# A change to a kernel

A Trainium2 kernel in Tile for eight cores. Each change is traced through the code before it is run; then its result is given, and at the end why.

## The inputs

From the reference program:

~~~python
kernel_name = 'mk_early_fusion_d1_tok_img1024_r4_4831ce'
~~~

The reference program's inputs, by name, type and shape, before any split over the cores:

~~~text
x: bfloat16 [16, 3, 96, 96]
txt: bfloat16 [16, 32, 256]
L0_tok_cls_token: bfloat16 [1, 1, 256]
L0_tok_cls_pos_embedding: bfloat16 [1, 1, 256]
L0_tok_ln1_g: bfloat16 [768]
L0_tok_ln1_b: bfloat16 [768]
L0_tok_W: bfloat16 [768, 256]
L0_tok_bias: bfloat16 [256]
L0_tok_ln2_g: bfloat16 [256]
L0_tok_ln2_b: bfloat16 [256]
L0_attn_wq: bfloat16 [256, 256]
L0_attn_wk: bfloat16 [256, 256]
L0_attn_wv: bfloat16 [256, 256]
L0_ffn_shared_up: bfloat16 [1, 256, 1024]
L0_ffn_shared_down: bfloat16 [1, 1024, 256]
L0_ffn_routed_up: bfloat16 [8, 256, 1024]
L0_ffn_routed_down: bfloat16 [8, 1024, 256]
L0_ffn_router_w: bfloat16 [256, 8]
~~~

## The kernel

This version passes the check below.

~~~python
import numpy as np
import ml_dtypes
from concourse import mybir
from concourse.libnrt import PhysicalAddress
from concourse.replica_groups import get_dma_mask_from_physical, logical_to_physical_core_id
BF = mybir.dt.bfloat16
F32 = mybir.dt.float32
F16 = mybir.dt.float16
ALU = mybir.AluOpType
ACT = mybir.ActivationFunctionType
AX = mybir.AxisListType
EPS = 1e-5
NP_, NT = 72, 66
NTOK = NP_ + NT
def input_shard_spec():
    s = ("core_a", "core_b", "hbm")
    return {"x": (s, None, None, None), "txt": (s, None, None)}
def _consts():
    bf = ml_dtypes.bfloat16
    ppos = np.tile(np.arange(1, 37), 2)
    tpos = np.concatenate([np.tile(np.arange(37, 69), 2), [0, 0]])
    pos = np.concatenate([ppos, tpos]).astype(np.float32)
    i = np.arange(128, dtype=np.float32)
    theta = np.power(np.float32(10000.0), -2.0 * (i - 1.0) / 256).astype(np.float32)
    ang = (pos[:, None] * theta[None, :]).astype(np.float32)
    cos, sin = np.cos(ang).T, np.sin(ang).T
    rope = (np.stack([cos, sin, -sin], 1) / 4.0).reshape(128, 414)
    yy, xx = np.meshgrid(np.arange(6), np.arange(6), indexing="ij")
    omega = np.arange(64, dtype=np.float32) / np.float32(63)
    omega = (1.0 / np.power(np.float32(10000.0), omega)).astype(np.float32)
    y = yy.reshape(-1)[:, None].astype(np.float32) * omega[None]
    x = xx.reshape(-1)[:, None].astype(np.float32) * omega[None]
    pe = np.concatenate([np.sin(x), np.cos(x), np.sin(y), np.cos(y)], 1).astype(np.float32)
    pe2 = np.concatenate([pe, pe], 0)
    pb = np.repeat([0, 1], 36)
    tb = np.concatenate([np.repeat([0, 1], 32), [0, 1]])
    bat = np.concatenate([pb, tb])
    cbb = np.zeros((72, 276), np.float32)
    for r in range(72):
        cbb[r, pb[r] * 69 + ppos[r]] = 1
    for r in range(66):
        cbb[r, 138 + tb[r] * 69 + tpos[r]] = 1
    return rope.astype(np.float16), pe2, cbb.astype(bf)
def kernel(tc, ins, outs):
    nc = tc.nc
    out = outs[0]
    rope_c, pe_c, cbb_c = _consts()
    rope_d = nc.inline_tensor(rope_c, name="ropec")
    pe_d = nc.inline_tensor(pe_c, name="pec")
    cbb_d = nc.inline_tensor(cbb_c, name="cbbc")
    V, S, G, T = nc.vector, nc.scalar, nc.gpsimd, nc.tensor
    with tc.sbuf_pool(name="sb", bufs=1) as sb, tc.sbuf_pool(name="hid", bufs=5) as hp, \
            tc.psum_pool(name="ps", bufs=5) as ps, tc.psum_pool(name="pacc", bufs=1) as pacc:
        def bank(name, dt=F32):
            return ps.tile([128, 512 if dt == F32 else 1024], dt, name=name, tag="bank")
        with tc.manual_schedule():
            S.preload_act_table_set("abs_reciprocal_sqrt_and_small")
            xs = sb.tile([48, 2, 6, 96], BF, name="xs")
            wsb = sb.tile([49, 16, 256], BF, name="wsb")
            idb = sb.tile([128, 128], BF, name="idb")
            msk = sb.tile([48, 16, 3], BF, name="msk")
            cbb = sb.tile([72, 276], BF, name="cbb")
            cf = sb.tile([128, 414], F16, name="cf")
            pe = sb.tile([NP_, 256], F32, name="pe")
            gst = sb.tile([48, 2, 48], BF, name="gst")
            tin = sb.tile([NT, 256], BF, name="tin")
            tps = sb.tile([NT, 256], BF, name="tps")
            wq = sb.tile([128, 2, 256], BF, name="wq")
            wk = sb.tile([128, 2, 256], BF, name="wk")
            wv = sb.tile([128, 2, 256], BF, name="wv")
            g2 = sb.tile([NP_, 256], BF, name="g2")
            b2 = sb.tile([NP_, 256], BF, name="b2")
            rwb = sb.tile([128, 2, 8], BF, name="rwb")
            lrow = sb.tile([98, 72], F16, name="lrow")
            x = ins["x"]
            wview = ins["L0_tok_W"].rearrange("(ph pw c) d -> c ph pw d", ph=16, pw=16, c=3)
            def ldx(e, b, c):
                e.dma_start(out=xs[c * 16:c * 16 + 16, b], in_=x[b, c].rearrange("(hp ph) w -> ph hp w", ph=16))
            def ldw(e, c):
                e.dma_start(out=wsb[c * 16:c * 16 + 16], in_=wview[c])
            SP = nc.sync
            def row1(ap):
                return ap.rearrange("(a d) -> a d", a=1)
            dum = sb.tile([128, 512], BF, name="dum")
            V.memset(dum[:], 0.0)
            def ldgb(e, k, nm):
                e.dma_start(out=gst[:, k], in_=ins[nm].rearrange("(a p f) -> a p f", a=1, p=16).to_broadcast([3, 16, 48]))
            ldgb(SP, 0, "L0_tok_ln1_g")
            V.memset(msk[:], 0.0)
            V.memset(msk[0:16, :, 0], 1.0)
            V.memset(msk[0:32, :, 1], 1.0)
            V.memset(msk[0:16, :, 1], 0.0)
            V.memset(msk[32:48, :, 2], 1.0)
            ldx(G, 1, 2)
            ldx(G, 1, 1)
            ldw(G, 2)
            ldgb(G, 1, "L0_tok_ln1_b")
            G.dma_start(out=wsb[48:49, 15, :], in_=row1(ins["L0_tok_bias"]))
            for b, c in ((0, 0), (0, 1), (0, 2), (1, 0)):
                ldx(SP, b, c)
            ldw(SP, 0)
            ldw(SP, 1)
            SP.dma_start(out=tin[0:64], in_=ins["txt"].rearrange("b t d -> (b t) d"))
            G.dma_start(out=tin[64:66], in_=ins["L0_tok_cls_token"].rearrange("a b d -> (a b) d").to_broadcast([2, 256]))
            G.dma_start(out=tps[64:66], in_=ins["L0_tok_cls_pos_embedding"].rearrange("a b d -> (a b) d").to_broadcast([2, 256]))
            G.dma_start(out=b2[:], in_=row1(ins["L0_tok_ln2_b"]).to_broadcast([NP_, 256]))
            G.dma_start(out=pe[:], in_=pe_d[:])
            G.memset(idb[:], 0.0)
            G.affine_select(out=idb[:], in_=idb[:], compare_op=ALU.not_equal, fill=1.0, base=0, pattern=[[-1, 128]], channel_multiplier=1)
            G.memset(lrow[:], 0.0)
            G.tensor_copy(out=lrow[0:72], in_=idb[0:72, 0:72])
            SP.dma_start(out=wq[:], in_=ins["L0_attn_wq"].rearrange("(p r) i -> p r i", r=2))
            SP.dma_start(out=wk[:], in_=ins["L0_attn_wk"].rearrange("(p r) i -> p r i", r=2))
            ups, dns = [], []
            srcs = [(ins["L0_ffn_shared_up"], ins["L0_ffn_shared_down"], 0)]
            srcs += [(ins["L0_ffn_routed_up"], ins["L0_ffn_routed_down"], e) for e in range(8)]
            for i in range(9):
                ups.append(sb.tile([128, 2, 1024], BF, name=f"u{i}"))
                dns.append(sb.tile([128, 8, 256], BF, name=f"d{i}"))
            def ldu(i):
                SP.dma_start(out=ups[i][:], in_=srcs[i][0][srcs[i][2]].rearrange("(c p) f -> p c f", p=128))
            def ldd(i):
                SP.dma_start(out=dns[i][:], in_=srcs[i][1][srcs[i][2]].rearrange("(p c) d -> p c d" if i else "(c p) d -> p c d", c=8))
            SP.dma_start(out=g2[:], in_=row1(ins["L0_tok_ln2_g"]).to_broadcast([NP_, 256]))
            SP.dma_start(out=wv[:], in_=ins["L0_attn_wv"].rearrange("(r p) i -> p r i", r=2))
            ldu(0)
            SP.dma_start(out=cf[:], in_=rope_d[:])
            SP.dma_start(out=cbb[:], in_=cbb_d[:])
            ldu(1)
            for i in range(2, 8):
                ldu(i)
                ldd(i - 2)
            ldd(6)
            ldu(8)
            ldd(7)
            for c0 in (0, 4):
                SP.dma_start(out=dns[8][:, c0:c0 + 4], in_=srcs[8][1][7].rearrange("(p c) d -> p c d", c=8)[:, c0:c0 + 4])
            ones = sb.tile([128, 98], BF, name="ones")
            V.memset(ones[:], 1.0)
            onef = sb.tile([98, 1], F32, name="onef")
            V.memset(onef[:], 1.0)
            eps_t = sb.tile([128, 1], F32, name="eps_t")
            V.memset(eps_t[:], EPS)
            mab = sb.tile([98, 2], F32, name="mab")
            V.memset(mab[96:98, 0:1], 0.0)
            V.memset(mab[96:97, 0:1], -1.0 / 768)
            V.memset(mab[96:98, 1:2], 1.0)
            V.memset(mab[96:97, 1:2], 0.0)
            xg = sb.tile([49, 16, 98], F16, name="xg")
            V.memset(xg[0:48, :, 72:96], 0.0)
            V.memset(xg[32:49, 15, :], 0.0)
            V.memset(xg[32:49, 15, 97:98], 1.0)
            y = [pacc.tile([128, 512], F32, name=f"y{dc}") for dc in range(2)]
            pfin = pacc.tile([128, 512], F32, name="pfin")
            def warm(k, src=None, n=128):
                a = dum if src is None else src
                for _ in range(k):
                    T.matmul(pfin[:, 0:n], lhsT=a[:, 0:128], rhs=a[:, 0:n], start=True, stop=True)
            warm(6, None, 512)
            pgb = y[1]
            gbs = sb.tile([48, 16], BF, name="gbs")
            xv = xs[:].rearrange("p b h (w q) -> p (b h w) q", q=16)
            xsq = sb.tile([48, 72, 16], BF, name="xsq")
            pst = bank("pst")
            ps2 = bank("ps2")
            R = slice(96, 98)
            h = {}
            h["T"] = sb.tile([NT, 258], F16, name="hT")
            gsel = sb.tile([48, 2, 16, 3], BF, name="gsel")
            def sel_gb(k, dst):
                V.tensor_tensor(out=gsel[:, k], in0=gst[:, k].rearrange("p (w c) -> p w c", c=3), in1=msk[:], op=ALU.mult)
                with nc.allow_low_precision(reason="one of the three is not zero"):
                    V.tensor_reduce(out=dst, in_=gsel[:, k], axis=AX.X, op=ALU.add)
            row = sb.tile([98, 6, 72], F32, name="row")
            erow = sb.tile([98, 72], F32, name="erow")
            sel_gb(0, gbs[:])
            V.tensor_copy(out=xg[0:48, :, 96], in_=gbs[:])
            for b in range(2):
                bs = slice(b * 36, b * 36 + 36)
                V.tensor_tensor(out=xg[0:48, :, bs].rearrange("p q n -> p n q"), in0=xv[:, bs, :],
                                in1=gbs[:].unsqueeze(1).to_broadcast([48, 36, 16]), op=ALU.mult)
                S.activation(out=xsq[0:48, bs, :], in_=xv[:, bs, :], func=ACT.Square)
            def sums(dst, src, q0=0, q1=16):
                for q in range(q0, q1):
                    T.matmul(dst[R, 0:72], lhsT=ones[:48, 0:2], rhs=src[:, :, q], start=(q == 0), stop=(q == 15))
            warm(1, None, 512)
            warm(1, None, 256)
            sums(pst, xv)
            sums(ps2, xsq)
            S.activation(out=row[R, 1], in_=pst[R, 0:72], func=ACT.Square, scale=1.0 / 768)
            sel_gb(1, xg[0:48, :, 97])
            V.scalar_tensor_tensor(out=row[R, 2], in0=ps2[R, 0:72], scalar=1.0 / 768, in1=row[R, 1], op0=ALU.mult, op1=ALU.subtract)
            V.tensor_scalar(out=row[R, 0], in0=pst[R, 0:72], scalar1=mab[R, 0:1], scalar2=None, op0=ALU.mult)
            S.activation(out=row[R, 3], in_=row[R, 2], func=ACT.Abs_reciprocal_sqrt, bias=eps_t[R], scale=1.0)
            S.copy(out=h["T"][0:64, 0:256], in_=tin[0:64])
            cv = sb.tile([128, 385], BF, name="cv")
            G.memset(cv[:, 0:384], -1.0 / 256)
            G.memset(cv[:, 384:385], 1.0 / 256)
            G.tensor_scalar(out=cv[:, 128:256], in0=idb[:], scalar1=-1.0 / 256, scalar2=None, op0=ALU.add)
            badd = sb.tile([NP_, 256], F32, name="badd")
            G.tensor_tensor(out=badd[:], in0=b2[:], in1=pe[:], op=ALU.add)
            G.dma_start(out=rwb[:], in_=ins["L0_ffn_router_w"].rearrange("(c p) e -> p c e", p=128))
            idf = sb.tile([128, 128], F32, name="idf")
            G.tensor_copy(out=idf[:], in_=idb[:])
            rw = sb.tile([128, 2, 8], F32, name="rw")
            resb = sb.tile([69, 2, 256], F32, name="resb")
            h["P"] = sb.tile([NP_, 258], F16, name="hP")
            V.memset(h["T"][:, 256:257], 1.0)
            rope = cf[:, 0:414].rearrange("p (s n) -> p s n", s=3)
            rqk = sb.tile([128, 4, 2, 69], F16, name="rqk")
            vb_ = sb.tile([69, 2, 258], F16, name="vb_")
            V.memset(vb_[:, :, 257:258], 1.0)
            aTb = sb.tile([128, 2, 2, 69], F16, name="aTb")
            def bn(src, n, name):
                st = sb.tile([128, 6], F32, name="st_" + name)
                V.bn_stats(out=st[:n], in_=src)
                return st
            def ag(st, n, out_):
                V.bn_aggr(out=out_, in_=st[:n])
            def rst(n, name, var, bias=None, scale=1.0):
                r = sb.tile([128, 1], F32, name="rs_" + name)
                S.activation(out=r[:n], in_=var, func=ACT.Abs_reciprocal_sqrt,
                             bias=(eps_t[:n] if bias is None else bias), scale=scale)
                return r
            def tr_cen(pt, hx, n, rhs):
                for ic in range(2):
                    o = pt[:, ic * n:(ic + 1) * n]
                    T.matmul(o, lhsT=hx[:, ic * 128:(ic + 1) * 128], rhs=rhs, start=True, stop=False)
                    T.matmul(o, lhsT=hx[:, 257:258].to_broadcast([n, 128]), rhs=rhs, start=False, stop=True)
            def mm_qk(pq, n, cols, qk):
                w = wT["qk"[qk]]
                for s, r_ in enumerate((0, 1, 0)):
                    o = (qk * 3 + s) * n
                    for ic in range(2):
                        T.matmul(pq[:, o:o + n], lhsT=w[:, ic, r_, :], rhs=cols(ic), start=(ic == 0), stop=(ic == 1))
            def rope_mul(pq, n, tab, nm_, step):
                pqv = pq[:, 0:6 * n].rearrange("p (k s m) -> p k s m", k=2, s=3)
                t = sb.tile([128, 2, 2, n], F16, name=f"t{step}{nm_}")
                if step == 0:
                    V.tensor_tensor(out=t[:], in0=pqv[:, :, 0:2], op=ALU.mult,
                                    in1=tab[:, 0, :].unsqueeze(1).unsqueeze(1).to_broadcast([128, 2, 2, n]))
                else:
                    V.tensor_tensor(out=t[:], in0=pqv[:, :, 1:3], op=ALU.mult,
                                    in1=tab[:, 1:3, :].unsqueeze(1).to_broadcast([128, 2, 2, n]))
                return t[:].rearrange("p k s n -> p (k s) n")
            ptw, wT = {}, {}
            def tr_w(nm, w):
                ptw[nm] = bank("pt" + nm, BF)
                for ic in range(2):
                    for r in range(2):
                        T.transpose(ptw[nm][:, (ic * 2 + r) * 128:(ic * 2 + r + 1) * 128], w[:, r, ic * 128:(ic + 1) * 128], idb)
            def cp_w(nm):
                wT[nm] = sb.tile([128, 2, 2, 128], BF, name="wT" + nm)
                S.copy(out=wT[nm][:].rearrange("p a b c -> p (a b c)"), in_=ptw[nm][:, 0:512])
            ecol = sb.tile([72, 1], F32, name="ecol")
            pA = [bank("pA"), y[0]]
            kq = lambda q: 49 if q == 15 else 48
            for c in range(2):
                for q in range(16):
                    T.matmul(pA[c][:98, 0:128], lhsT=xg[0:kq(q), q, :], rhs=wsb[0:kq(q), q, c * 128:c * 128 + 128], start=(q == 0), stop=(q == 15))
            V.tensor_scalar(out=erow[R], in0=row[R, 2], scalar1=EPS, scalar2=EPS, op0=ALU.add, op1=ALU.mult)
            V.tensor_tensor(out=h["T"][64:66, 0:256], in0=tin[64:66], in1=tps[64:66], op=ALU.add)
            V.scalar_tensor_tensor(out=row[R, 4], in0=row[R, 2], scalar=EPS, in1=row[R, 3], op0=ALU.add, op1=ALU.mult)
            V.scalar_tensor_tensor(out=lrow[R], in0=row[R, 4], scalar=mab[R, 1:2], in1=row[R, 0], op0=ALU.mult, op1=ALU.add)
            mvT = sb.tile([NT, 2], F32, name="mvT")
            ag(bn(h["T"][:, 0:256], NT, "aT"), NT, mvT[:])
            uc = sb.tile([98, 256], F16, name="uc")
            for c in range(2):
                S.copy(out=uc[:, c * 128:c * 128 + 128], in_=pA[c][:98, 0:128])
            rsT = rst(NT, "aT", mvT[:, 1:2])
            pU = bank("pU")
            def ln2_half(c):
                T.matmul(pU[:72, c * 128:c * 128 + 128], lhsT=lrow[:], rhs=uc[:, c * 128:c * 128 + 128], start=True, stop=True)
            ln2_half(0)
            V.tensor_scalar(out=h["T"][:, 257:258], in0=mvT[:, 0:1], scalar1=-1.0, scalar2=None, op0=ALU.mult)
            tr_w("q", wq)
            tr_w("k", wk)
            ln2_half(1)
            T.matmul(pgb[:72, 256:257], lhsT=erow[96:97, :], rhs=onef[96:97, :], start=True, stop=True)
            yy = pU[:72, 0:256]
            dgT = sb.tile([NT, NT], F16, name="dgT")
            V.tensor_scalar(out=dgT[:], in0=idb[:NT, :NT], scalar1=rsT[:NT], scalar2=None, op0=ALU.mult)
            st2 = bn(yy, 72, "p2")
            V.tensor_copy(out=ecol[:], in_=pgb[:72, 256:257])
            cp_w("q")
            patT = bank("patT")
            tr_cen(patT, h["T"], NT, dgT[:])
            cp_w("k")
            mv2 = sb.tile([72, 2], F32, name="mv2")
            ag(st2, 72, mv2[:])
            rs2 = rst(72, "p2", mv2[:, 1:2], ecol[:])
            aTt = sb.tile([128, 2, NT], F16, name="aTt")
            S.copy(out=aTt[:].rearrange("p c n -> p (c n)"), in_=patT[:, 0:2 * NT])
            zz = sb.tile([NP_, 256], F32, name="zz")
            V.scalar_tensor_tensor(out=zz[:], in0=yy, scalar=mv2[:, 0:1], in1=g2[:], op0=ALU.subtract, op1=ALU.mult)
            pwv = bank("pwv")
            for ic in range(2):
                for r in range(2):
                    T.matmul(pwv[:, ic * 256:(ic + 1) * 256], lhsT=wv[:, r, ic * 128:(ic + 1) * 128],
                             rhs=cv[:, 128 - r * 128:384 - r * 128], start=(r == 0), stop=(r == 1))
            for ic in range(2):
                for r in range(2):
                    T.matmul(pgb[:, 300 + ic:301 + ic], lhsT=wv[:, r, ic * 128:(ic + 1) * 128], rhs=cv[:, 384:385],
                             start=(r == 0), stop=(r == 1))
            wvT = sb.tile([128, 2, 257], F16, name="wvT")
            S.copy(out=wvT[:, :, 0:256], in_=pwv[:, 0:512].rearrange("p (c n) -> p c n", c=2))
            S.copy(out=wvT[:, :, 256], in_=pgb[:, 300:302])
            smP = sb.tile([72, 4], F32, name="smP")
            pqT = bank("pqT")
            for qk in range(2):
                mm_qk(pqT, NT, lambda ic: aTt[:, ic, :], qk)
            V.scalar_tensor_tensor(out=h["P"][:, 0:256], in0=zz[:], scalar=rs2[:NP_], in1=badd[:], op0=ALU.mult, op1=ALU.add,
                                   accum_out=smP[:, 0:1])
            warm(2, None, 512)
            G.tensor_copy(out=aTb[:, :, :, 37:69], in_=aTt[:, :, 0:64].rearrange("p c (b t) -> p c b t", b=2))
            G.tensor_copy(out=aTb[:, :, :, 0], in_=aTt[:, :, 64:66])
            V.tensor_scalar(out=h["P"][:, 257:258], in0=smP[:, 0:1], scalar1=-1.0 / 256, scalar2=None, op0=ALU.mult)
            V.scalar_tensor_tensor(out=smP[:, 2:3], in0=smP[:, 0:1], scalar=1.0 / 65536, in1=smP[:, 0:1], op0=ALU.mult, op1=ALU.mult)
            sqs = sb.tile([72, 256], BF, name="sqs")
            S.activation(out=sqs[:], in_=h["P"][:, 0:256], func=ACT.Square, accum_out=smP[:, 1:2])
            patP = bank("patP")
            tr_cen(patP, h["P"], 72, idb[:72, :72])
            t0 = rope_mul(pqT, NT, rope[:, :, 72:138], "T", 0)
            S.copy(out=aTb[:, :, :, 1:37], in_=patP[:, 0:144].rearrange("p (c b t) -> p c b t", c=2, b=2))
            V.scalar_tensor_tensor(out=smP[:, 3:4], in0=smP[:, 1:2], scalar=1.0 / 256, in1=smP[:, 2:3], op0=ALU.mult, op1=ALU.subtract)
            t1 = rope_mul(pqT, NT, rope[:, :, 72:138], "T", 1)
            S.activation(out=h["P"][:, 256:257], in_=smP[:, 3:4], func=ACT.Abs_reciprocal_sqrt, bias=eps_t[:72], scale=1.0)
            S.preload_act_table_set("natural_log_exp_and_others")
            pqP = bank("pqP")
            prs = bank("prs")
            mm_qk(pqP, 72, lambda ic: aTb[:, ic, :, 1:37], 0)
            T.matmul(prs[:, 0:72], lhsT=h["P"][:, 256:257].to_broadcast([72, 128]), rhs=idb[:72, :72], start=True, stop=True)
            mm_qk(pqP, 72, lambda ic: aTb[:, ic, :, 1:37], 1)
            tab = sb.tile([128, 3, 72], F16, name="tab")
            V.tensor_tensor(out=tab[:], in0=rope[:, :, 0:72], in1=prs[:, 0:72].unsqueeze(1).to_broadcast([128, 3, 72]), op=ALU.mult)
            G.tensor_tensor(out=rqk[:, :, :, 37:69], in0=t0[:, :, 0:64].rearrange("p k (b t) -> p k b t", b=2),
                            in1=t1[:, :, 0:64].rearrange("p k (b t) -> p k b t", b=2), op=ALU.add)
            G.tensor_tensor(out=rqk[:, :, :, 0], in0=t0[:, :, 64:66], in1=t1[:, :, 64:66], op=ALU.add)
            G.tensor_copy(out=rw[:], in_=rwb[:])
            pqPv = pqP[:, 0:432].rearrange("p (k s m) -> p k s m", k=2, s=3)
            rp = sb.tile([128, 2, 2, 2, 2, 36], F16, name="rp")
            def rope_p(b, step):
                bs = slice(b * 36, b * 36 + 36)
                if step < 2:
                    tb_ = tab[:, 0:1, bs] if step == 0 else tab[:, 1:3, bs]
                    V.tensor_tensor(out=rp[:, b, step], in0=pqPv[:, :, step:step + 2, bs],
                                    in1=tb_.unsqueeze(1).to_broadcast([128, 2, 2, 36]), op=ALU.mult)
                else:
                    r_ = rp[:, b].rearrange("p z k s n -> p z (k s) n")
                    V.tensor_tensor(out=rqk[:, :, b, 1:37], in0=r_[:, 0], in1=r_[:, 1], op=ALU.add)
            for b, step in ((0, 0), (0, 1), (1, 0), (0, 2), (1, 1), (1, 2)):
                rope_p(b, step)
            hb = sb.tile([69, 2, 256], F32, name="hb")
            hm = sb.tile([69, 2, 2], F32, name="hm")
            for b in range(2):
                o = y[b][:69, 0:258]
                T.matmul(o, lhsT=cbb[:72, b * 69:b * 69 + 69], rhs=h["P"][:], start=True, stop=False)
                T.matmul(o, lhsT=cbb[:66, 138 + b * 69:207 + b * 69], rhs=h["T"][:], start=False, stop=True)
            pv = [bank("pv0"), bank("pv1")]
            for b in range(2):
                for ic in range(2):
                    T.matmul(pv[b][:69, 0:257], lhsT=aTb[:, ic, b, :], rhs=wvT[:, ic], start=(ic == 0), stop=(ic == 1))
            for b in range(2):
                S.copy(out=hm[:, b], in_=y[b][:69, 256:258])
            for b in range(2):
                S.activation(out=vb_[:, b, 0:257], in_=pv[b][:69, 0:257], func=ACT.Copy, scale=hm[:, b, 0:1])
            def center_h(b):
                if b == 0:
                    S.activation(out=hb[:, b], in_=y[b][:69, 0:256], func=ACT.Identity, bias=hm[:, b, 1:2], scale=1.0)
                else:
                    V.tensor_scalar(out=hb[:, b], in0=y[b][:69, 0:256], scalar1=hm[:, b, 1:2], scalar2=None, op0=ALU.add)
            pS, pT, nm, prT, ri, pO, h1, h1t, ph, rsb = ({} for _ in range(10))
            vr = sb.tile([69, 2, 2], F32, name="vr")
            sq0 = sb.tile([69, 256], BF, name="sq0")
            lnv = sb.tile([69, 2], F32, name="lnv")
            mean = sb.tile([69, 4], F32, name="mean")
            a2b = sb.tile([128, 2, NTOK], F16, name="a2b")
            def scores(b):
                pS[b] = bank(f"pS{b}")
                pT[b] = bank(f"pT{b}")
                for s in range(2):
                    T.matmul(pS[b][:69, 0:69], lhsT=rqk[:, s, b, :], rhs=rqk[:, 2 + s, b, :], start=(s == 0), stop=(s == 1))
                for s in range(2):
                    T.matmul(pT[b][:69, 0:69], lhsT=rqk[:, 2 + s, b, :], rhs=rqk[:, s, b, :], start=(s == 0), stop=False)
            def rmax(b):
                nm[b] = sb.tile([69, 1], BF, name=f"nm{b}")
                V.tensor_reduce(out=nm[b][:], in_=pS[b][:69, 0:69], axis=AX.X, op=ALU.max, negate=True)
            def sub_max(b):
                T.matmul(pT[b][:69, 0:69], lhsT=nm[b][:].to_broadcast([69, 69]), rhs=idb[:69, :69], start=False, stop=True)
            def expo(b):
                prT[b] = sb.tile([69, 69], F16, name=f"prT{b}")
                S.activation(out=prT[b][:], in_=pT[b][:69, 0:69], func=ACT.Exp)
            def attend(b):
                T.matmul(pS[b][:69, 100:101], lhsT=prT[b][:], rhs=vb_[:, b, 257:258], start=True, stop=True)
                pO[b] = bank(f"pO{b}")
                T.matmul(pO[b][:69, 0:257], lhsT=prT[b][:], rhs=vb_[:, b, 0:257], start=True, stop=True)
            def recip(b):
                ri[b] = sb.tile([69, 1], F32, name=f"ri{b}")
                if b == 0:
                    V.reciprocal(out=ri[b][:], in_=pS[b][:69, 100:101])
                else:
                    S.activation(out=lnv[:, 0:1], in_=pS[b][:69, 100:101], func=ACT.Ln)
                    S.activation(out=ri[b][:], in_=lnv[:, 0:1], func=ACT.Exp, scale=-1.0)
            def post_h(b):
                h1[b] = sb.tile([69, 256], F32, name=f"h1{b}")
                V.scalar_tensor_tensor(out=h1[b][:], in0=pO[b][:69, 0:256], scalar=ri[b][:], in1=hb[:, b], op0=ALU.mult, op1=ALU.add)
            def tr_h(b):
                ph[b] = bank(f"ph{b}")
                for ic in range(2):
                    T.transpose(ph[b][:, ic * 69:(ic + 1) * 69], h1[b][:, ic * 128:(ic + 1) * 128], idf[:69, :69])
            def cp_h(b):
                h1t[b] = sb.tile([128, 2, 69], F32, name=f"h1t{b}")
                V.tensor_copy(out=h1t[b][:].rearrange("p c t -> p (c t)"), in_=ph[b][:, 0:138])
            def rstd(b, var, scale):
                rsb[b] = sb.tile([69, 1], F16, name=f"rsb{b}")
                S.activation(out=lnv[:, b:b + 1], in_=var, func=ACT.Ln, bias=eps_t[:69], scale=scale)
                S.activation(out=rsb[b][:], in_=lnv[:, b:b + 1], func=ACT.Exp, scale=-0.5)
            def bc_rs(b):
                T.matmul(prb[:, b * 69:b * 69 + 69], lhsT=rsb[b][:].to_broadcast([69, 128]), rhs=idb[:69, :69], start=True, stop=True)
            def norm(b):
                V.tensor_tensor(out=a2b[:, :, b * 69:b * 69 + 69], in0=h1t[b][:],
                                in1=prb[:, b * 69:b * 69 + 69].unsqueeze(1).to_broadcast([128, 2, 69]), op=ALU.mult)
            def logits(b):
                for ic in range(2):
                    T.matmul(pl[:69, b * 8:b * 8 + 8], lhsT=h1t[b][:, ic, :], rhs=rw[:, ic, :], start=(ic == 0), stop=(ic == 1))
            scores(0)
            center_h(0)
            warm(1, None, 256)
            scores(1)
            rmax(0)
            sub_max(0)
            rmax(1)
            expo(0)
            warm(1, None, 256)
            sub_max(1)
            expo(1)
            center_h(1)
            attend(0)
            recip(0)
            attend(1)
            recip(1)
            warm(1, None, 256)
            post_h(0)
            warm(2, None, 512)
            tr_h(0)
            S.activation(out=sq0[:], in_=h1[0][:], func=ACT.Square, accum_out=vr[:, 0, 1:2])
            post_h(1)
            for b in range(2):
                V.tensor_tensor(out=mean[:, b:b + 1], in0=pO[b][:69, 256:257], in1=ri[b][:], op=ALU.mult)
            warm(1, None, 512)
            tr_h(1)
            rstd(0, vr[:, 0, 1:2], 1.0 / 256)
            st1 = bn(h1[1][:], 69, "b1")
            cp_h(0)
            ag(st1, 69, vr[:, 1, :])
            rstd(1, vr[:, 1, 1:2], 1.0)
            junk = sb.tile([128, 1], F32, name="junk")
            S.preload_act_table_set("gelu_and_others")
            pl = bank("pl")
            prb = bank("prb")
            bc_rs(0)
            warm(1, None, 512)
            logits(0)
            norm(0)
            cp_h(1)
            def residual():
                G.tensor_tensor(out=mean[:, 0:2], in0=mean[:, 0:2], in1=hm[:, :, 1], op=ALU.subtract)
                for b in range(2):
                    G.tensor_scalar(out=mean[:, 2 + b:3 + b], in0=rsb[b][:], scalar1=1.0, scalar2=None, op0=ALU.add)
                for b in range(2):
                    G.tensor_scalar(out=resb[:, b], in0=h1[b][:], scalar1=mean[:, 2 + b:3 + b], scalar2=mean[:, b:b + 1],
                                    op0=ALU.mult, op1=ALU.add)
            gat = sb.tile([69, 2, 8], F16, name="gat")
            def router():
                lg = pl[:69, 0:16].rearrange("p (g e) -> p g e", g=2)
                rhalf = sb.tile([69, 2], F32, name="rhalf")
                for b in range(2):
                    V.tensor_scalar(out=rhalf[:, b:b + 1], in0=rsb[b][:], scalar1=0.5, scalar2=None, op0=ALU.mult)
                m8 = sb.tile([69, 2, 8], F32, name="m8")
                for gi in range(2):
                    V.max(out=m8[:, gi, :], in_=lg[:, gi, :])
                wk_ = sb.tile([69, 6, 2, 8], F32, name="wk_")
                dl, th, mg, ex, rc = (wk_[:, i] for i in range(5))
                V.tensor_tensor(out=dl, in0=lg, in1=m8[:, :, 0:1].to_broadcast([69, 2, 8]), op=ALU.subtract)
                for gi in range(2):
                    S.activation(out=th[:, gi, :], in_=dl[:, gi, :], func=ACT.Tanh, scale=rhalf[:, gi:gi + 1])
                V.tensor_tensor(out=mg, in0=lg, in1=m8[:, :, 1:2].to_broadcast([69, 2, 8]), op=ALU.is_ge)
                V.tensor_scalar(out=rc, in0=th, scalar1=-1.0, scalar2=1.0, op0=ALU.mult, op1=ALU.add)
                V.reciprocal(out=rc, in_=rc)
                V.scalar_tensor_tensor(out=ex, in0=th, scalar=1.0, in1=rc, op0=ALU.add, op1=ALU.mult)
                es = sb.tile([69, 2], F32, name="es")
                V.tensor_reduce(out=es[:], in_=ex, axis=AX.X, op=ALU.add)
                V.tensor_tensor(out=ex, in0=ex, in1=mg, op=ALU.mult)
                V.reciprocal(out=es[:], in_=es[:])
                V.tensor_tensor(out=gat[:], in0=ex, in1=es[:].unsqueeze(2).to_broadcast([69, 2, 8]), op=ALU.mult)
            gb = sb.tile([128, 8, NTOK], F16, name="gb")
            def gate_bcast():
                for e0 in (0, 3, 6):
                    ne = min(3, 8 - e0)
                    pg = bank("pg")
                    for e in range(ne):
                        for b in range(2):
                            T.matmul(pg[:, e * NTOK + b * 69:e * NTOK + b * 69 + 69], lhsT=gat[:, b, e0 + e:e0 + e + 1].to_broadcast([69, 128]),
                                     rhs=idb[:69, :69], start=True, stop=True)
                    (S.copy if e0 == 3 else V.tensor_copy)(out=gb[:, e0:e0 + ne].rearrange("p a b -> p (a b)"), in_=pg[:, 0:ne * NTOK])
            hids = {}
            pb = {}
            def ucol(i, ic, f):
                return ups[i][:, ic, f * 128:(f + 1) * 128] if i == 0 else ups[i][:, ic, f:1024:8]
            def up_mm(f0, i, c0, c1, fs=(0, 1, 2)):
                for f in fs[:8 - f0]:
                    for ic in range(2):
                        T.matmul(pb[f0][:, f * NTOK + c0:f * NTOK + c1], lhsT=ucol(i, ic, f0 + f), rhs=a2b[:, ic, c0:c1],
                                 start=(ic == 0), stop=(ic == 1))
            def gelu(i, f0):
                nf = min(3, 8 - f0)
                S.activation(out=hids[i][:, f0:f0 + nf, :].rearrange("p a b -> p (a b)"), in_=pb[f0][:, 0:nf * NTOK], func=ACT.Gelu)
            def up(i):
                hids[i] = hp.tile([128, 8, NTOK], F16, name="hid")
                for f0 in (0, 3, 6):
                    pb[f0] = bank("pb")
                    up_mm(f0, i, 0, NTOK)
                    gelu(i, f0)
            def gate_mul(i):
                for f0 in (0, 3, 6):
                    nf = min(3, 8 - f0)
                    hv = hids[i][:, f0:f0 + nf, :]
                    V.tensor_tensor(out=hv, in0=hv, in1=gb[:, i - 1, :].unsqueeze(1).to_broadcast([128, nf, NTOK]), op=ALU.mult)
            yacc = {(0, 0): y[0][:, 0:69], (0, 1): y[0][:, 69:138], (1, 0): y[1][:, 0:69], (1, 1): pfin[:, 0:69]}
            def down_mm(i, b, dc, f):
                T.matmul(yacc[b, dc], lhsT=dns[i][:, f, dc * 128:(dc + 1) * 128], rhs=hids[i][:, f, b * 69:b * 69 + 69],
                         start=(i == 0 and f == 0 and (b, dc) != (0, 1)), stop=(f == 7 and (i, b, dc) in ((7, 1, 1), (8, 0, 1), (8, 1, 0))))
            def down(i):
                for dc in range(2):
                    for f in range(8):
                        for b in range(2):
                            down_mm(i, b, dc, f)
            def down_part(i, b, dc, fs=range(8)):
                for f in fs:
                    down_mm(i, b, dc, f)
            hids[0] = hp.tile([128, 8, NTOK], F16, name="hid")
            for f0 in (0, 3, 6):
                pb[f0] = bank("pb")
                if f0 == 3:
                    up_mm(f0, 0, 0, 69, (0, 1))
                    bc_rs(1)
                    norm(1)
                    up_mm(f0, 0, 0, 69, (2,))
                else:
                    up_mm(f0, 0, 0, 69)
            logits(1)
            for f0 in (0, 3, 6):
                up_mm(f0, 0, 69, NTOK)
                gelu(0, f0)
                if f0 == 0:
                    router()
            up(1)
            residual()
            up(2)
            down(0)
            gate_bcast()
            up(3)
            for i in range(1, 6):
                gate_mul(i)
                down(i)
                if i + 3 <= 7:
                    up(i + 3)
            gate_mul(6)
            gate_mul(7)
            for dc in range(2):
                for b in range(2):
                    down_part(6, b, dc)
                if dc == 0:
                    up(8)
            gate_mul(8)
            ysb = sb.tile([128, 2, 138], F16, name="ysb")
            fin = [sb.tile([69, 256], BF, name=f"fin{b}") for b in range(2)]
            every = [sb.tile([69, 8, 256], BF, name=f"every{b}") for b in range(2)]
            for b in range(2):
                G.memset(every[b][:], 0.0)
            pf = [bank(f"pf{k}") for k in range(3)]
            def tr_out(b, dc):
                T.matmul(pf[b + b * dc][:69, dc * 128:dc * 128 + 128], lhsT=ysb[:, b, dc * 69:dc * 69 + 69], rhs=idb[:], start=True, stop=True)
            def add_out(b, dc):
                cs = slice(dc * 128, dc * 128 + 128)
                V.tensor_tensor(out=fin[b][:, cs], in0=pf[b + b * dc][:69, cs], in1=resb[:, b, cs], op=ALU.add)
            for i in (7, 8):
                down_part(i, 0, 0)
                down_part(i, 0, 1)
            S.copy(out=ysb[:, 0, :], in_=y[0][:, 0:138])
            down_part(7, 1, 1)
            S.copy(out=ysb[:, 1, 69:138], in_=yacc[1, 1])
            down_part(7, 1, 0, range(0, 4))
            tr_out(0, 0)
            tr_out(0, 1)
            add_out(0, 0)
            add_out(0, 1)
            down_part(7, 1, 0, range(4, 8))
            down_part(8, 1, 0)
            S.copy(out=ysb[:, 1, 0:69], in_=yacc[1, 0])
            T.matmul(pf[2][:69, 128:256], lhsT=ysb[:, 1, 69:138], rhs=idb[:], start=True, stop=False)
            for f in range(8):
                if f == 6:
                    tr_out(1, 0)
                    add_out(1, 0)
                T.matmul(pf[2][:69, 128:256], lhsT=hids[8][:, f, 69:138], rhs=dns[8][:, f, 128:256], start=False, stop=(f == 7))
            add_out(1, 1)
        cuts = [(0, 0, 69), (1, 0, 36), (1, 36, 69)]
        with tc.collective(replica_groups=[list(range(8))], shared_outs=[every[0][:], every[1][:]], sems=3) as cc:
            for arm in tc.SwitchCoreId([mybir.EngineType.Pool], n=256):
                me = arm.logical % 8
                src = logical_to_physical_core_id(arm.logical, arm.node_id_4, trn_type="TRN2")
                dst = logical_to_physical_core_id(arm.logical - me, arm.node_id_4, trn_type="TRN2")
                pa = PhysicalAddress.from_phys(dst, node_id=arm.node_id_4)
                mask = get_dma_mask_from_physical(src, dst)
                if me:
                    for k, (b, p0, p1) in enumerate(cuts):
                        cc.remote_dma(every[b][p0:p1, me], fin[b][p0:p1], remote_sem=cc.sems[k], pid=pa.pnc, routing_id=pa.rid,
                                      dma_engine_mask=mask)
                else:
                    cc.wait_entry_barrier(synchronizes=[every[0][:], every[1][:]])
                    n_in = 0
                    for r in range(1, 8):
                        p = logical_to_physical_core_id(arm.logical + r, arm.node_id_4, trn_type="TRN2")
                        n_in += bin(get_dma_mask_from_physical(p, dst)).count("1")
                    for k, (b, p0, p1) in enumerate(cuts):
                        cc.wait_inc(cc.sems[k], n_in, acquire=[every[b][p0:p1]])
        ov = out.rearrange("(r b) t d -> b t r d", b=2)
        for b in range(2):
            S.dma_start(out=ov[b, :, 0], in_=fin[b][:])
        for b, p0, p1 in cuts:
            SP.dma_start(out=ov[b, p0:p1, 1:8], in_=every[b][p0:p1, 1:8])
~~~

## The check

Each version is built for the chip and then run in the instruction-level simulator with its race detector on. The run must end, and the outputs must be finite and agree with the reference within bounds. A version can fail by a data race, a semaphore race, a deadlock, NaN or inf, wrong values, a read of memory that it has not written, or a refusal by the build. The simulator fills memory that was never written with NaN and refuses most reads of bytes that still belong to an earlier tile. Tile gives a tile its slot at its first write; tiles of one tag take their slots in the order in which the code first writes them, while other ready work may be reordered; a deadlock over slots is found when the kernel is built.

## Change 1, to the kernel above

~~~diff
--- before.py
+++ after.py
@@ -109,6 +109,7 @@
             G.affine_select(out=idb[:], in_=idb[:], compare_op=ALU.not_equal, fill=1.0, base=0, pattern=[[-1, 128]], channel_multiplier=1)
             G.memset(lrow[:], 0.0)
             G.tensor_copy(out=lrow[0:72], in_=idb[0:72, 0:72])
+            G.dma_start(out=rwb[:], in_=ins["L0_ffn_router_w"].rearrange("(c p) e -> p c e", p=128))
             SP.dma_start(out=wq[:], in_=ins["L0_attn_wq"].rearrange("(p r) i -> p r i", r=2))
             SP.dma_start(out=wk[:], in_=ins["L0_attn_wk"].rearrange("(p r) i -> p r i", r=2))
             ups, dns = [], []
@@ -199,7 +200,6 @@
             G.tensor_scalar(out=cv[:, 128:256], in0=idb[:], scalar1=-1.0 / 256, scalar2=None, op0=ALU.add)
             badd = sb.tile([NP_, 256], F32, name="badd")
             G.tensor_tensor(out=badd[:], in0=b2[:], in1=pe[:], op=ALU.add)
-            G.dma_start(out=rwb[:], in_=ins["L0_ffn_router_w"].rearrange("(c p) e -> p c e", p=128))
             idf = sb.tile([128, 128], F32, name="idf")
             G.tensor_copy(out=idf[:], in_=idb[:])
             rw = sb.tile([128, 2, 8], F32, name="rw")
@@ -252,7 +252,6 @@
             def cp_w(nm):
                 wT[nm] = sb.tile([128, 2, 2, 128], BF, name="wT" + nm)
                 S.copy(out=wT[nm][:].rearrange("p a b c -> p (a b c)"), in_=ptw[nm][:, 0:512])
-            ecol = sb.tile([72, 1], F32, name="ecol")
             pA = [bank("pA"), y[0]]
             kq = lambda q: 49 if q == 15 else 48
             for c in range(2):
@@ -265,34 +264,39 @@
             mvT = sb.tile([NT, 2], F32, name="mvT")
             ag(bn(h["T"][:, 0:256], NT, "aT"), NT, mvT[:])
             uc = sb.tile([98, 256], F16, name="uc")
+            ucs = sb.tile([98, 2], F16, name="ucs")
             for c in range(2):
-                S.copy(out=uc[:, c * 128:c * 128 + 128], in_=pA[c][:98, 0:128])
+                S.activation(out=uc[:, c * 128:c * 128 + 128], in_=pA[c][:98, 0:128], func=ACT.Copy, accum_out=ucs[:, c:c + 1])
             rsT = rst(NT, "aT", mvT[:, 1:2])
             pU = bank("pU")
             def ln2_half(c):
                 T.matmul(pU[:72, c * 128:c * 128 + 128], lhsT=lrow[:], rhs=uc[:, c * 128:c * 128 + 128], start=True, stop=True)
             ln2_half(0)
+            T.matmul(pU[:72, 257:258], lhsT=erow[96:97, :], rhs=onef[96:97, :], start=True, stop=True)
             V.tensor_scalar(out=h["T"][:, 257:258], in0=mvT[:, 0:1], scalar1=-1.0, scalar2=None, op0=ALU.mult)
             tr_w("q", wq)
+            ln2_half(1)
+            for c in range(2):
+                T.matmul(pU[:72, 256:257], lhsT=lrow[:], rhs=ucs[:, c:c + 1], start=(c == 0), stop=(c == 1))
+            yy = pU[:72, 0:256]
             tr_w("k", wk)
-            ln2_half(1)
-            T.matmul(pgb[:72, 256:257], lhsT=erow[96:97, :], rhs=onef[96:97, :], start=True, stop=True)
-            yy = pU[:72, 0:256]
+            mng = sb.tile([72, 2], F32, name="mng")
+            ssq = sb.tile([72, 1], F32, name="ssq")
+            zz = sb.tile([NP_, 256], F32, name="zz")
+            sqs = sb.tile([72, 256], BF, name="sqs")
+            S.activation(out=sqs[:], in_=yy, func=ACT.Square, accum_out=ssq[:])
+            V.tensor_scalar(out=mng[:, 0:1], in0=pU[:72, 256:257], scalar1=-1.0 / 256, scalar2=None, op0=ALU.mult)
+            V.scalar_tensor_tensor(out=zz[:], in0=yy, scalar=mng[:, 0:1], in1=g2[:], op0=ALU.add, op1=ALU.mult)
+            V.scalar_tensor_tensor(out=mng[:, 1:2], in0=mng[:, 0:1], scalar=mng[:, 0:1], in1=pU[:72, 257:258], op0=ALU.mult, op1=ALU.subtract)
+            rs2 = rst(72, "p2", ssq[:], mng[:, 1:2], -1.0 / 256)
+            cp_w("q")
             dgT = sb.tile([NT, NT], F16, name="dgT")
             V.tensor_scalar(out=dgT[:], in0=idb[:NT, :NT], scalar1=rsT[:NT], scalar2=None, op0=ALU.mult)
-            st2 = bn(yy, 72, "p2")
-            V.tensor_copy(out=ecol[:], in_=pgb[:72, 256:257])
-            cp_w("q")
             patT = bank("patT")
             tr_cen(patT, h["T"], NT, dgT[:])
-            cp_w("k")
-            mv2 = sb.tile([72, 2], F32, name="mv2")
-            ag(st2, 72, mv2[:])
-            rs2 = rst(72, "p2", mv2[:, 1:2], ecol[:])
             aTt = sb.tile([128, 2, NT], F16, name="aTt")
             S.copy(out=aTt[:].rearrange("p c n -> p (c n)"), in_=patT[:, 0:2 * NT])
-            zz = sb.tile([NP_, 256], F32, name="zz")
-            V.scalar_tensor_tensor(out=zz[:], in0=yy, scalar=mv2[:, 0:1], in1=g2[:], op0=ALU.subtract, op1=ALU.mult)
+            cp_w("k")
             pwv = bank("pwv")
             for ic in range(2):
                 for r in range(2):
@@ -302,35 +306,34 @@
                 for r in range(2):
                     T.matmul(pgb[:, 300 + ic:301 + ic], lhsT=wv[:, r, ic * 128:(ic + 1) * 128], rhs=cv[:, 384:385],
                              start=(r == 0), stop=(r == 1))
+            smP = sb.tile([72, 4], F32, name="smP")
+            V.scalar_tensor_tensor(out=h["P"][:, 0:256], in0=zz[:], scalar=rs2[:NP_], in1=badd[:], op0=ALU.mult, op1=ALU.add,
+                                   accum_out=smP[:, 0:1])
+            G.tensor_copy(out=aTb[:, :, :, 37:69], in_=aTt[:, :, 0:64].rearrange("p c (b t) -> p c b t", b=2))
+            G.tensor_copy(out=aTb[:, :, :, 0], in_=aTt[:, :, 64:66])
+            V.tensor_scalar(out=h["P"][:, 257:258], in0=smP[:, 0:1], scalar1=-1.0 / 256, scalar2=None, op0=ALU.mult)
+            stP = bn(h["P"][:, 0:256], 72, "aP")
+            patP = bank("patP")
+            warm(1, None, 256)
+            tr_cen(patP, h["P"], 72, idb[:72, :72])
+            pqT = bank("pqT")
+            for qk in range(2):
+                mm_qk(pqT, NT, lambda ic: aTt[:, ic, :], qk)
+            S.copy(out=aTb[:, :, :, 1:37], in_=patP[:, 0:144].rearrange("p (c b t) -> p c b t", c=2, b=2))
+            t0 = rope_mul(pqT, NT, rope[:, :, 72:138], "T", 0)
+            ag(stP, 72, smP[:, 2:4])
+            t1 = rope_mul(pqT, NT, rope[:, :, 72:138], "T", 1)
+            S.activation(out=h["P"][:, 256:257], in_=smP[:, 3:4], func=ACT.Abs_reciprocal_sqrt, bias=eps_t[:72], scale=1.0)
             wvT = sb.tile([128, 2, 257], F16, name="wvT")
             S.copy(out=wvT[:, :, 0:256], in_=pwv[:, 0:512].rearrange("p (c n) -> p c n", c=2))
             S.copy(out=wvT[:, :, 256], in_=pgb[:, 300:302])
-            smP = sb.tile([72, 4], F32, name="smP")
-            pqT = bank("pqT")
-            for qk in range(2):
-                mm_qk(pqT, NT, lambda ic: aTt[:, ic, :], qk)
-            V.scalar_tensor_tensor(out=h["P"][:, 0:256], in0=zz[:], scalar=rs2[:NP_], in1=badd[:], op0=ALU.mult, op1=ALU.add,
-                                   accum_out=smP[:, 0:1])
-            warm(2, None, 512)
-            G.tensor_copy(out=aTb[:, :, :, 37:69], in_=aTt[:, :, 0:64].rearrange("p c (b t) -> p c b t", b=2))
-            G.tensor_copy(out=aTb[:, :, :, 0], in_=aTt[:, :, 64:66])
-            V.tensor_scalar(out=h["P"][:, 257:258], in0=smP[:, 0:1], scalar1=-1.0 / 256, scalar2=None, op0=ALU.mult)
-            V.scalar_tensor_tensor(out=smP[:, 2:3], in0=smP[:, 0:1], scalar=1.0 / 65536, in1=smP[:, 0:1], op0=ALU.mult, op1=ALU.mult)
-            sqs = sb.tile([72, 256], BF, name="sqs")
-            S.activation(out=sqs[:], in_=h["P"][:, 0:256], func=ACT.Square, accum_out=smP[:, 1:2])
-            patP = bank("patP")
-            tr_cen(patP, h["P"], 72, idb[:72, :72])
-            t0 = rope_mul(pqT, NT, rope[:, :, 72:138], "T", 0)
-            S.copy(out=aTb[:, :, :, 1:37], in_=patP[:, 0:144].rearrange("p (c b t) -> p c b t", c=2, b=2))
-            V.scalar_tensor_tensor(out=smP[:, 3:4], in0=smP[:, 1:2], scalar=1.0 / 256, in1=smP[:, 2:3], op0=ALU.mult, op1=ALU.subtract)
-            t1 = rope_mul(pqT, NT, rope[:, :, 72:138], "T", 1)
-            S.activation(out=h["P"][:, 256:257], in_=smP[:, 3:4], func=ACT.Abs_reciprocal_sqrt, bias=eps_t[:72], scale=1.0)
             S.preload_act_table_set("natural_log_exp_and_others")
             pqP = bank("pqP")
             prs = bank("prs")
             mm_qk(pqP, 72, lambda ic: aTb[:, ic, :, 1:37], 0)
+            mm_qk(pqP, 72, lambda ic: aTb[:, ic, :, 1:37], 1)
+            warm(1, None, 256)
             T.matmul(prs[:, 0:72], lhsT=h["P"][:, 256:257].to_broadcast([72, 128]), rhs=idb[:72, :72], start=True, stop=True)
-            mm_qk(pqP, 72, lambda ic: aTb[:, ic, :, 1:37], 1)
             tab = sb.tile([128, 3, 72], F16, name="tab")
             V.tensor_tensor(out=tab[:], in0=rope[:, :, 0:72], in1=prs[:, 0:72].unsqueeze(1).to_broadcast([128, 3, 72]), op=ALU.mult)
             G.tensor_tensor(out=rqk[:, :, :, 37:69], in0=t0[:, :, 0:64].rearrange("p k (b t) -> p k b t", b=2),
~~~

### Trace

1. Hunks in order.
 - The `rwb` DMA on G moves ahead of the `cv` work.
 - `ecol` disappears.
 - `ucs` [98,2] F16 is new. The two `uc` copies become `S.activation(... func=ACT.Copy, accum_out=ucs[:, c:c + 1])`.
 - The `erow` matmul moves from `pgb` column 256 to `pU` column 257. Two matmuls add a row sum in `pU` column 256.
 - `mng` and `ssq` replace `st2`, `mv2` and `ecol`. `zz` and `sqs` move up, and `rs2` takes new arguments.
 - `cp_w("k")` moves behind the `aTt` copy.
 - `patP` is now first written before `pqT`. `bn`/`ag` replace the Square sum for `smP`. The `wvT` copies move later, and the warm-ups and `prs` are reordered.

2. `rwb` DMA. The tile is made at the top, and the only reader is `G.tensor_copy(out=rw[:], in_=rwb[:])`, much later. No other writer exists, so this closes.

3. Removed names. `ecol` and `mv2` were read only in the old `rs2` and `zz`, and `st2` only in the old `ag`. All of these are removed. `sqs` and `zz` are still created before their first use, at the new place. No dangling name remains.

4. Does the new formula give the same value? `lrow` row 96 is -mean, and row 97 is (var+EPS)*rstd, which is the std. So `pU[:, 0:256]` is std times the projected token, and the epsilon to add is `erow` = (var+EPS)*EPS, now in column 257. `ucs` holds the row sums of `uc` in two halves; through the same `lrow` they give the row sum S of `yy` in column 256.
 - `mng0` = -S/256 = -m.
 - `zz` = (yy + mng0)*g2, as before.
 - `mng1` = m*m - e.
 - `rs2` uses scale -1/256, giving -ssq/256 + m² - e = -(var + e). The function is `Abs_reciprocal_sqrt`, so the sign drops out and 1/sqrt(var+e) results.
 The values agree.

5. Is F16 precise enough for `ucs`? The relative rounding is about 2^-11 of a sum over 128 columns, then divided by 256. The mean shifts by far less than the F16 rounding already present in `uc`. Range: for ordinary projections the sums stay well below 65504. No fault in the values is seen.

6. PSUM bits in `pU`. The order is: `ln2_half(0)` start on columns 0:128, `erow` start on column 257, `ln2_half(1)` start on 128:256, column 256 with c=0 start, then c=1 without start. The Trainium skill page on PSUM says that `first_mm` clears bits over the bank, not data. The groups closed earlier keep their data. Between c=0 and c=1 no other matmul starts in this bank, so c=1 finds its bit set and adds. The order that would break it, a start between the two, is absent: `tr_w("k", wk)` stands after both.

7. Row tiles in `pU`: `erow[96:97]` has K=1 starting at partition 96, while `lrow` uses 98 rows from partition 0. Could two row tiles write one bank at once? The tile of the `lrow` matmuls spans row group 3 as well, so the two share rows of the array and are not disjoint row tiles. The neighbours on either side are the `lrow` matmul before and transposes with 128 rows after. A collision needs concurrency, which shared row groups do not offer.

8. Slots of tag "bank", five, first written in this order: pst, ps2, pA, pU, ptq, ptk, patT, pwv, patP, pqT, pqP, prs, pv0, pv1.
 - patP needs `pU` free. Its readers are the Square, `mng0`, `zz` and `mng1`, all of which precede `h["P"]`, which patP reads anyway.
 - pqT needs `cp_w("q")`; pqP needs the `aTt` copy; prs needs `cp_w("k")`; pv0 needs the `wvT` copy, whose output its matmuls read.
 Each reader is written before the new first write.

9. Cycle over queues?
 - S order: Square, rs2, cp q, aTt, cp k, aTb copy, rsqrt, wvT.
 - V order: mng0, zz, mng1, dgT, h["P"], 257, bn, t0, ag, t1.
 - PE order: column 256, ptk, patT, pwv, pgb 300, warm, patP, pqT, pqP, prs.
 rs2 waits for mng1, which waits for PE column 256. patT waits for dgT; h["P"] waits for rs2. patP waits for h["P"]; pqT waits for cp k, which waits for aTt and so for patT. t0 waits for pqT, and ag comes after it on V; rsqrt waits for ag, and prs waits for rsqrt. The aTb copy waits only for patP. Every edge goes forward, so no cycle exists.

10. The later `wvT` copy reads `pgb` = `y[1]` columns 300:302. The next writer of that bank is the `cbb` matmul into `y[b][:69, 0:258]`, printed after the copy, and Tile orders it by bank. The start there clears bits only. The S copy depends on PE work already issued.

11. Concurrent reads of `pU`: S squares `yy` while V reads columns 256, 257 and `yy`. The Trainium skill counts read against read on one bank as a collision, but every access goes through the one tile `pU`, so Tile orders engine pairs on that bank.

12. Operands. `mng1` has one PSUM input, `pU` column 257, and an SBUF scalar and in0. `zz` has one PSUM input. All start at partition 0. `bn(h["P"][:, 0:256], 72, "aP")` reads F16, and `ag` writes mean and variance into `smP[:, 2:4]`; column 3 is then read with `eps_t`. `smP` column 0 is still written by the accumulator before its reader. Column 256 of `h["P"]` is written by S and read only by `prs` and the `cbb` matmuls, later.

13. Unwritten bytes: `pA[c][:98]` is written over all 98 rows, so `ucs` has all 98; `lrow` is memset, then filled. `erow` and `onef` rows 96 are written earlier. Nothing is read unwritten.

14. Does the builder refuse `accum_out` in F16? The passing code gives every other `accum_out` an F32 tile, and wraps only the BF16 add `tensor_reduce` in `allow_low_precision`. The new activation has no such wrapper. The Trainium skill speaks of fp32 sums in the accumulator and does not say that the written output must be fp32. No printed line decides it, so this stays an open risk.

15. Weighing: no certain fault was found. The riskiest new access is the accumulation into `pU` column 256, closed by `start=(c == 0), stop=(c == 1)` with no start in between. The remaining risk is a refusal of the F16 `accum_out` at build. The forecast is a pass.

Verdict before the run: it passes the check (chance of passing: 77 in 100).

### Result

The version was refused by the build.

~~~text
ValueError: Not accumulating in float32! This might be a precision bug. Fix or silence `with nc.allow_low_precision(reason=...):`
~~~

## Trying a fix

Step 14: the message's "Not accumulating in float32!" fits `ucs`, an F16 [98, 2] tile used as `accum_out`, the only non-F32 one. The sums need an F32 tile; a rounded F16 copy must still feed the matmul, whose `lhsT=lrow` is F16.

~~~diff
--- before.py
+++ after.py
@@ -266,6 +266,8 @@
             uc = sb.tile([98, 256], F16, name="uc")
             ucs = sb.tile([98, 2], F16, name="ucs")
+            ucf = sb.tile([98, 2], F32, name="ucf")
             for c in range(2):
-                S.activation(out=uc[:, c * 128:c * 128 + 128], in_=pA[c][:98, 0:128], func=ACT.Copy, accum_out=ucs[:, c:c + 1])
+                S.activation(out=uc[:, c * 128:c * 128 + 128], in_=pA[c][:98, 0:128], func=ACT.Copy, accum_out=ucf[:, c:c + 1])
+            V.tensor_copy(out=ucs[:], in_=ucf[:])
             rsT = rst(NT, "aT", mvT[:, 1:2])
             pU = bank("pU")
~~~

The sums now accumulate in `ucf`, F32, and one copy on V rounds both columns before the `pU` column 256 matmuls read them. The copy waits only for the two S activations, which wait for the `pA` matmuls, so no cycle arises, and it costs 8 bytes a partition. What remains is a fault hidden behind the refusal, in the K=1 matmul between the `lrow` ones or in the new variance. A pass is likelier. Chance of passing: 83 in 100.

The patched version passed the check.

The run confirms that an F32 `accum_out` satisfies the build and that the values stay within bounds; the patched version was not run on a chip. The patch meets the build's rule and keeps the change, at the price of one V copy. It does not make the sums that reach the matmul more precise: they are rounded to F16 in `ucs` as before, only by a separate copy. The Trainium skill's page on the ScalarE activation tables says that the engine adds fp32 results into its accumulator, so the refused form would likely have rounded only once too, when `accum_out` was written. The patch thus quiets the build's guard rather than removes a wrong value that a run has shown. That the F16 copy "must still feed the matmul" is inferred: no run tried F32 `ucs` against `lrow`. "8 bytes a partition" is the data; the slot is padded to 32.

## Why change 1 failed

The rule that decides the case is the build's: the `accum_out` of an `activation` must be written in float32 unless an enclosing `nc.allow_low_precision` accepts less. Before the change the two `uc` copies were plain `S.copy` calls with no accumulator output, so the rule did not touch them. The other new accumulator output, `ssq`, is F32, and `smP` stays F32.

On a chip. The build refuses this version, so no program exists and nothing reaches a chip.

The trace in hindsight. Step 14 fell short. It asked the right question, "Does the builder refuse `accum_out` in F16?", noted that every other `accum_out` is F32 and that the new call has no wrapper, and then said "No printed line decides it". The printed code did point one way: `sel_gb` wraps a `V.tensor_reduce` with `op=ALU.add` into sixteen-bit outputs (`gbs` in BF16, a column of `xg` in F16) in `nc.allow_low_precision`, while the BF16 `tensor_reduce` in `rmax`, with `op=ALU.max`, has no wrapper. That contrast suggests a guard on low-precision adds, and the check's list of failures names a refusal by the build. The `accum_out` of an `activation` is such an add. Step 15 then forecast a pass over this risk.

Steps 8 and 9 hold. pqP takes the slot of patT, so it waits for the `aTt` copy. pqT takes the slot of ptq, so its slot waits for `cp_w("q")`, and its second half also waits for `cp_w("k")` because it reads `wT["k"]`. The pass of the patched version is in line with both.

To carry over. When a change adds an `accum_out` to an `activation`, read the dtype of its tile: if it is not F32, look for an enclosing `nc.allow_low_precision`, as the summing `tensor_reduce` in `sel_gb` has and the max one in `rmax` does not need.
